# A change to a kernel

A Trainium2 kernel in raw Bass. Each change is traced through the code before it is run; then its result is given, and at the end why.

## The inputs

From the reference program:

~~~python
kernel_name = 'mk_decoder_postln_d1_seqx_r8_1d619e'
~~~

The reference program's inputs, by name, type and shape:

~~~text
x: float32 [4, 256, 128]
ctx_1024: float32 [4, 256, 128]
L0_attn_w_qkv: float32 [128, 384]
L0_attn_b_qkv: float32 [384]
L0_attn_w_out: float32 [128, 128]
L0_attn_b_out: float32 [128]
L0_xattn_Wq: float32 [128, 128]
L0_xattn_bq: float32 [128]
L0_xattn_Wk: float32 [128, 128]
L0_xattn_bk: float32 [128]
L0_xattn_Wv: float32 [128, 128]
L0_xattn_bv: float32 [128]
L0_xattn_Wo: float32 [128, 128]
L0_xattn_bo: float32 [128]
L0_ffn_router_w: float32 [16, 128]
L0_ffn_gate_up_w: float32 [16, 128, 256]
L0_ffn_down_w: float32 [16, 128, 128]
L0_ffn_shared_gate_w: float32 [256, 128]
L0_ffn_shared_up_w: float32 [256, 128]
L0_ffn_shared_down_w: float32 [128, 256]
~~~

## The kernel

This version passes the check below. Parts that the changes do not touch are left out, as marked.

~~~python
from contextlib import ExitStack
import numpy as np
import concourse.bass as bass
from concourse import mybir
F32 = mybir.dt.float32
F32R = mybir.dt.float32r
BF16 = mybir.dt.bfloat16
U32 = mybir.dt.uint32
ALU = mybir.AluOpType
ACT = mybir.ActivationFunctionType
AX = mybir.AxisListType
B, S, D, H, HD = 4, 256, 128, 16, 8
WINDOW = 128
HALF = WINDOW // 2
N_TOK = B * S
P = 128
NT = S // P
E, TOP_K, F = 16, 2, 128
NSH = 2
NE = E + NSH
EPS = 1e-5
SCALE = float(HD) ** -0.5
BAND = P + HALF
MASKED = -1e30
NJ = 2 * B
NPART = 3
KS_ROWS, KT_ROWS = 72, 75
AHEAD = 22
VW = 32
TWO_ONES = 1.0 + 16256.0 / 8388608.0
ONES0, ONES_ROWS = 64, 32
CH = S
CT = CH // P
NC = N_TOK // CH
PT_RING, W_RING = 8, 9
NS = 4
GU_RING = 4
SPLIT0, SPLIT_STEP = 68, 4
POOL_OF_4 = 2
BAND_LAG = 1
W_AHEAD = 8
DOWN_LAG = 6
PART_LAG = 2
LATE_RING = 8
FULL_RING = 6
GU_CH = 2 * 2 * F
MOE0 = NJ * H
EARLY0, EARLY_STEP, EARLY = 105, 1, 23
LAST = MOE0 + NC * NE - EARLY + 14
SPLIT_DOWN0, DOWN_CH = MOE0 - 15, 2
THREE = range(EARLY, NC * NE - 2)
BQ, BK, BV, XQ, XQS, XK, XKS, XV = range(8)
WQ, WQS, WK, WKS, WV, WO = range(6)
def is_local(j):
    return j < B
LOCAL_AT = {"q": -49, "q_hi": -47, "q_mid": -44, "k_stack": -40, "q_stack": -40, "v": -20, "neg_max": -7, "nm_turn": -5, "o_even": 14,
            "o_odd": 18, "norm0": 20, "norm1": 22, "o_turn": 24, "proj": 26, "ln": 27, "y_turn": 29}
CROSS_AT = {"k": -50, "k_hi": -47, "k_mid": -45, "k_stack": -40, "q": -34, "q_hi": -33, "q_mid": -32, "q_stack": -32, "v": -29,
            "neg_max": -7, "nm_turn": -6, "o_even": 13, "o_odd": 18, "norm0": 20, "norm1": 22, "o_turn": 24,
            "proj": 26, "ln": 28, "y_turn": 30, "route": 31, "gates": 33, "w_turn": 35}
BLOCK_AT = {0: {"v": -3}, 1: {"v": -17}, 2: {"q": -55, "q_hi": -53, "q_mid": -50, "k_stack": -45, "q_stack": -45},
            3: {"k_stack": -31, "q_stack": -31}}
LAST_AT = {"o_odd": 16, "norm0": 17, "norm1": 20, "o_turn": 21, "proj": 22, "ln": 25, "y_turn": 26, "route": 28,
           "gates": 36, "w_turn": 41}
MOVED = {("act", "cross", "o_even"): 1, ("act", "cross", "route"): 1, ("act", "last", "o_odd"): 1,
         ("act", "last", "q_hi"): -1, ("dve", "last", "gates"): -1, ("dve", "last", "ln"): -1,
         ("dve", "last", "norm1"): -1}
PV_LAG = 6
WARM = 16
def tasks_at(n, engine="pe"):
    out = []
    for j in range(NJ):
        at = {**(LOCAL_AT if is_local(j) else CROSS_AT), **BLOCK_AT.get(j, {}), **(LAST_AT if j == NJ - 1 else {})}
        kind = "last" if j == NJ - 1 else "local" if is_local(j) else "cross"
        out += [(name, j) for name, d in at.items() if n == H * j + d + MOVED.get((engine, kind, name), 0)]
    return out
STEPS = range(-60, LAST)
A_TASKS = [t for n in STEPS for t in tasks_at(n) if t[0] in ("q", "k", "v", "nm_turn")]
K_ORDER = [j for n in STEPS for name, j in tasks_at(n) if name == ("q" if is_local(j) else "k")]
E_TASKS = [t for n in STEPS for t in tasks_at(n) if t[0] in ("norm0", "norm1", "o_turn", "proj", "y_turn", "route",
                                                             "w_turn")]
def unit_step(m):
    return EARLY0 + EARLY_STEP * m if m < EARLY else MOE0 + m - EARLY
def unit_at(n):
    found = [m for m in range(EARLY) if unit_step(m) == n] if n < MOE0 else [n - MOE0 + EARLY]
    return found[0] if found else None
def weigh_step(g):
    return 4 * g + PV_LAG if g < 4 * NJ - 1 else MOE0
def pool_bands(pair):
    return pair % 4 < POOL_OF_4
def bands_by_pool(pairs):
    return sum(pool_bands(pair) for pair in range(pairs))
TANH_LAST = 127
def expert_order(i):
    return (E + i) if i < NSH else i - NSH
def decoder_layer(nc, t, scratch_parts, scratch_w, out):
    ctx = ExitStack()
    with ctx:
        def sb(name, shape, dt=F32):
            return ctx.enter_context(nc.sbuf_tensor(name, shape, dt))
        def sem(name):
            return ctx.enter_context(nc.semaphore(name))
        def bank(name):
            return ctx.enter_context(nc.psum_tensor(name, [P, 512], F32))
        xT, ctxT = sb("xT", [P, N_TOK]), sb("ctxT", [P, N_TOK])
        x_tok = sb("x_tok", [P, B * NT, D])
        w_attn = sb("w_attn", [P, 4, D])
        w_cross = sb("w_cross", [P, 6, D])
        bias = sb("bias", [P, 8])
        out_bias = sb("out_bias", [P, 2, D])
        cos_t, sin_t = sb("cos_t", [P, S]), sb("sin_t", [P, S])
        ident = sb("ident", [P, P])
        ident_b = sb("ident_b", [P, P], BF16)
        band = sb("band", [P, NT * BAND], BF16)
        iota = sb("iota", [P, E])
        w_router = sb("w_router", [P, E])
        w_gu = sb("w_gu", [P, GU_RING, GU_CH])
        w_gu_hi = sb("w_gu_hi", [P, NE * 2 * F], F32R)
        w_gu_lo = sb("w_gu_lo", [P, NE * 2 * F], F32R)
        w_down = sb("w_down", [P, NE, D])
        half_neg = sb("half_neg", [P, NT])
        full = [sb("q_full", [P, S]), sb("k_full", [P, S])]
        rope = [sb("q_rope", [P, 2, S]), sb("k_rope", [P, 2, S])]
        rest = [sb("q_rest", [P, S]), sb("k_rest", [P, S])]
        parts = [sb("q_parts", [P, NPART, S], BF16), sb("k_parts", [P, NPART, S], BF16)]
        q_stack = [sb(f"q_stack{i}", [P, H, S], BF16) for i in range(NS)]
        k_stack = [sb(f"k_stack{i}", [P, H, S], BF16) for i in range(NS)]
        v_ones = [sb(f"v_ones{i}", [P, NT, H, VW]) for i in range(3)]
        row_max = [sb(f"row_max{i}", [P, NT, H]) for i in range(2)]
        nm_rest = sb("nm_rest", [P, 2, NT, H])
        nm = sb("nm", [P, NT, NPART, H], BF16)
        nm_t = sb("nm_t", [NPART * H, S], BF16)
        probs = sb("probs", [P, PT_RING, NT * S])
        oT = sb("oT", [P, 4, S])
        denom = sb("denom", [P, H])
        o_tok = sb("o_tok", [P, NT, D])
        oT_n = sb("oT_n", [P, S])
        z = sb("z", [P, NT, D])
        stats, mean_var = sb("stats", [P, NT, 6]), sb("mean_var", [P, NT, 2])
        var_eps, rstd = sb("var_eps", [P, NT]), sb("rstd", [P, NT])
        y1 = x_tok
        y1_res = xT[:, :].rearrange("p (n d) -> p n d", d=D)
        y1T = sb("y1T", [P, N_TOK])
        y2 = ctxT[:, :].rearrange("p (n d) -> p n d", d=D)
        y2T = y1T
        y2T_hi, y2T_lo = sb("y2T_hi", [P, N_TOK], F32R), sb("y2T_lo", [P, N_TOK], F32R)
        logits = sb("logits", [P, NT, E])
        top, top_at = sb("top", [P, NT, 8]), sb("top_at", [P, NT, 8], U32)
        top_f = sb("top_f", [P, NT, 8])
        gate_e, gate_s = sb("gate_e", [P, NT, TOP_K]), sb("gate_s", [P, NT, TOP_K])
        pick = sb("pick", [P, NT, E])
        w_full = sb("w_full", [P, NT, E])
        wT = sb("wT", [E, S])
        w_bc = [stack[:, h:h + 2, :].rearrange("p h s -> p (h s)").bitcast(F32)
                for stack, first in ((q_stack[0], 8), (k_stack[0], 4)) for h in range(first, H, 2)]
        downT = w_bc.pop()
        spare = q_stack[0][:, 0:8, :].rearrange("p h s -> p (h s)").bitcast(F32).rearrange("p (a b c) -> p a b c",
                                                                                          a=2, b=2)
        silu, h_raw = spare[:, 0], spare[:, 1]
        h_full = sb("h_full", [P, FULL_RING, CH])
        h_hi, h_lo = [stack[:, :, :].rearrange("p h s -> p (h s)").bitcast(F32R).rearrange("p (r c) -> p r c", c=CH)
                      for stack in (q_stack[3], k_stack[3])]
        routed_down = [stack[:, :, :].rearrange("p h s -> p (h s)").bitcast(F32R).rearrange("p (e d) -> p e d", d=D)
                       for stack in (q_stack[1], k_stack[1])]
        shared_down = [stack[:, 0:2 * NSH, :].rearrange("p h s -> p (h s)").bitcast(F32R).rearrange(
            "p (e d) -> p e d", d=D) for stack in (q_stack[2], k_stack[2])]
        spare = k_stack[0][:, 0:4, :].rearrange("p h s -> p (h s)").bitcast(F32).rearrange("p (a n d) -> p a n d",
                                                                                          a=2, d=D)
        z3, y3 = spare[:, 0], spare[:, 1]
        stats3, mean_var3 = sb("stats3", [P, CT, 6]), sb("mean_var3", [P, CT, 2])
        var_eps3, rstd3 = sb("var_eps3", [P, CT]), sb("rstd3", [P, CT])
        half_neg3 = sb("half_neg3", [P, CT])
        ps_s = [bank("ps_s0"), bank("ps_s1")]
        ps_t = [bank("ps_t0"), bank("ps_t1")]
        ps_o = [bank("ps_o0"), bank("ps_o1")]
        ps_a, ps_e = bank("ps_a"), bank("ps_e")
        ld_first, ld_v, ld_cross, ld_tok = sem("ld_first"), sem("ld_v"), sem("ld_cross"), sem("ld_tok")
        ld_x = sem("ld_x")
        masks_ready = sem("masks_ready")
        ld_gu, ld_route, ld_down = [sem(f"ld_gu{i}") for i in range(GU_RING)], sem("ld_route"), sem("ld_down")
        ones_made, cols_fixed = sem("ones_made"), sem("cols_fixed")
        res_ready = sem("res_ready")
        a_filled, e_filled = sem("a_filled"), sem("e_filled")
        roped = [sem("q_roped"), sem("k_roped")]
        full_ready = [sem("q_full_ready"), sem("k_full_ready")]
        hi_ready = [sem("q_hi"), sem("k_hi")]
        rest_ready = [sem("q_rest_ready"), sem("k_rest_ready")]
        mid_ready = [sem("q_mid_ready"), sem("k_mid_ready")]
        lo_ready = [sem("q_lo"), sem("k_lo")]
        scr_written = [sem("q_scr"), sem("k_scr")]
        stacked = [[sem(f"{x}_stacked{i}") for i in range(NS)] for x in "qk"]
        half_stacked = [sem("q_half_stacked"), sem("k_half_stacked")]
        v_ready = sem("v_ready")
        s_scored, max_ready = sem("s_scored"), sem("max_ready")
        nm_ready, nm_turned = sem("nm_ready"), sem("nm_turned")
        nm_stacked = [sem(f"nm_stacked{i}") for i in range(2)]
        t_scored, exp_done = sem("t_scored"), sem("exp_done")
        banded = sem("banded")
        pv_done, o_out = sem("pv_done"), sem("o_out")
        o_norm, o_turned, z_ready = sem("o_norm"), sem("o_turned"), sem("z_ready")
        var_ready, rstd_ready, y_ready = sem("var_ready"), sem("rstd_ready"), sem("y_ready")
        yT_ready, y2_split = sem("yT_ready"), sem("y2_split")
        y1_res_ready = sem("y1_res_ready")
        logits_ready = sem("logits_ready")
        top_ready, gate_exp, w_ready, wT_ready = sem("top_ready"), sem("gate_exp"), sem("w_ready"), sem("wT_ready")
        w_scr = sem("w_scr")
        w_bc_ready = [sem(f"w_bc_ready{i}") for i in range(W_RING)]
        gu_split = sem("gu_split")
        wd_hi, wd_lo = sem("wd_hi"), sem("wd_lo")
        h_hi_ready, h_lo_ready = sem("h_hi_ready"), sem("h_lo_ready")
        gu_done, silu_done, gu_read = sem("gu_done"), sem("silu_done"), sem("gu_read")
        h_ready, down_done = sem("h_ready"), sem("down_done")
        down_out_T, down_turned = sem("down_out_T"), sem("down_turned")
        var3_ready, rstd3_ready, y3_ready = sem("var3_ready"), sem("rstd3_ready"), sem("y3_ready")
        stored = sem("stored")
        dve_step = sem("dve_step")
        pool_step = sem("pool_step")
        def tok(b):
            return slice(b * S, (b + 1) * S)
        def a_turn(name, j):
            return A_TASKS.index((name, j))
        def e_turn(name, j):
            return E_TASKS.index((name, j))
        def turn_of(side, j):
            return K_ORDER.index(j) if side else j
        def sides_with_q(j):
            return (0, 1) if is_local(j) and j > 1 else (0,)
        def parts_of(side, j):
            if j == 1:
                return probs[:, side, 0:NPART * S // 2].bitcast(BF16).rearrange("p (a s) -> p a s", a=NPART)
            return parts[side]
        def score_of(j, i):
            return i % 8 // 4, 4 * (i // 8) + i % 4
        def q_cols(j, kt):
            return (HALF * kt, BAND) if is_local(j) else (0, S)
        def routed(m):
            return (m // NE) * E + max(0, m % NE - NSH)
        def in_parts(m):
            return m in THREE
        def part_turn(m):
            return m - THREE.start
        def down_part(side, e, count=1):
            part, at = (routed_down, e) if e < E else (shared_down, e - E)
            return part[side][:, at:at + count, :]
        def down_split_at(n):
            k = n - SPLIT_DOWN0
            return k if 0 <= k < NE // DOWN_CH else None
        def full_free(eng, m):
            prev = m - FULL_RING
            if prev >= 0 and in_parts(prev):
                eng.wait_ge(h_lo_ready, part_turn(prev) + 1)
            elif prev >= 0:
                eng.wait_ge(down_done, prev + 1)
        def gu_bank(m):
            return ps_s[m % 2] if m < EARLY else (ps_t + ps_s)[(m - EARLY) % 4]
        def bank_before(m):
            before = [k for k in range(m) if gu_bank(k) is gu_bank(m)]
            return before[-1] if before else None
        def gate_up_of(m):
            return gu_bank(m)[:, 0:CH], gu_bank(m)[:, CH:2 * CH]
        def down_out(c):
            return (ps_a, ps_o[0], ps_o[1], ps_a)[c][:, 0:CT * D]
        def scratch_rows(j, side):
            flat = scratch_parts[j, side].rearrange("a p t -> (a p t)")
            return flat.rearrange("(r n) -> r n", n=H * S)
        def halves(j):
            return (slice(0, H // 2), slice(H // 2, H)) if j == 0 or j >= B else (slice(0, H),)
        def write_q(eng, j):
            eng.wait_ge(lo_ready[0], j + 1)
            eng.wait_ge(mid_ready[0], j + 1)
            dst = scratch_rows(j, 0).rearrange("(a d) (h t) -> a (d h) t", a=NPART, h=H)
            eng.dma_start(dst.rearrange("a p t -> p a t"), parts_of(0, j)[:, :, :]).then_inc(scr_written[0], 16)
        def write_k(eng, j):
            rows = scratch_rows(j, 1).rearrange("(d b) (h t) -> b d h t", b=NPART, h=H)
            for b, ready in enumerate((hi_ready, mid_ready, lo_ready)):
                eng.wait_ge(ready[1], turn_of(1, j) + 1)
                eng.dma_start(rows[b], parts_of(1, j)[:, b, :]).then_inc(scr_written[1], 16)
        def stack_rows(side, j, heads):
            dst = (q_stack, k_stack)[side][j % NS][0:KS_ROWS, heads, :].rearrange("p h t -> p (h t)")
            src = scratch_rows(j, side).rearrange("r (h t) -> r h t", h=H)[:, heads, :].rearrange("r h t -> r (h t)")
            return dst, src
        def stack_sem(side, j, heads):
            return half_stacked[side] if heads.stop < H else stacked[side][j % NS]
        def read_q(eng, j, heads):
            if j >= NS:
                eng.wait_ge(t_scored, H * (j - NS + 1))
            eng.wait_ge(scr_written[0], 16 * (j + 1))
            dst, src = stack_rows(0, j, heads)
            eng.dma_start(dst, src.unsqueeze(1).to_broadcast([NPART * HD, NPART, src.shape[1]])
                          ).then_inc(stack_sem(0, j, heads), 16)
        def read_k(eng, j, heads):
            if j >= NS:
                eng.wait_ge(t_scored, H * (j - NS + 1))
            else:
                eng.wait_ge(ones_made, j + 1)
            eng.wait_ge(scr_written[1], 16 * NPART * (turn_of(1, j) + 1))
            dst, src = stack_rows(1, j, heads)
            rows = NPART * HD
            for a in range(NPART):
                eng.dma_start(dst[rows * a:rows * (a + 1)], src).then_inc(stack_sem(1, j, heads), 16)
        block = ctx.enter_context(nc.Block())
        @block.sync
        def _(sp):
            sp.dma_start(w_attn[:, 0:2], t["w_attn"][:, 0:2]).then_inc(ld_first, 16)
            sp.dma_start(w_attn[:, 2:4], t["w_attn"][:, 2:4]).then_inc(ld_v, 16)
            sp.dma_start(xT[:, S:N_TOK], t["xT"][:, S:N_TOK]).then_inc(ld_x, 16)
            sp.dma_start(x_tok[:], t["x"].rearrange("(n p) d -> p n d", p=P)).then_inc(ld_tok, 16)
            sp.dma_start(out_bias[:], t["out_bias"].partition_broadcast(P)).then_inc(ld_tok, 16)
            for n in STEPS:
                for name, j in tasks_at(n, "sp"):
                    if name == "q_mid" and is_local(j):
                        write_k(sp, j)
                    if name == "q_mid" and j == 1:
                        read_k(sp, 0, halves(0)[1])
                    if name == "q_mid" and j > 1:
                        write_q(sp, j)
                    if name == "k_mid":
                        write_k(sp, j)
                    if name == "k_stack":
                        if j in (2, 3):
                            sp.wait_ge(nm_stacked[j % 2], 16)
                        read_k(sp, j, slice(0, H) if j else halves(0)[0])
                    if name == "q_stack" and j:
                        for heads in halves(j):
                            read_q(sp, j, heads)
                    if name == "q_stack" and j == 2:
                        sp.dma_start(w_cross[:], t["w_cross"]).then_inc(ld_cross, 16)
                        sp.dma_start(ctxT[:], t["ctxT"]).then_inc(ld_cross, 16)
                        sp.dma_start(cos_t[:], t["cos"]).then_inc(ld_cross, 16)
                        sp.dma_start(sin_t[:], t["sin"]).then_inc(ld_cross, 16)
                        sp.dma_start(w_router[:], t["w_router"]).then_inc(ld_route, 16)
                        sp.dma_start(iota[:], t["iota"]).then_inc(ld_route, 16)
                for k in range(NE // 2):
                    if n == SPLIT0 + SPLIT_STEP * (k - GU_RING) + 1:
                        if k >= GU_RING:
                            sp.wait_ge(gu_split, 2 * (k - GU_RING + 1))
                        sp.dma_start(w_gu[:, k % GU_RING, :],
                                     t["w_gu"][:, k * GU_CH:(k + 1) * GU_CH]).then_inc(ld_gu[k % GU_RING], 16)
                        if k == 0:
                            sp.dma_start(w_down[:], t["w_down"]).then_inc(ld_down, 16)
                unit = unit_at(n)
                if unit is not None:
                    for m in (range(W_AHEAD) if unit == 0 else [unit + W_AHEAD - 1]):
                        if m >= NC * NE or m % NE < NSH:
                            continue
                        r = routed(m)
                        c = m // NE
                        sp.wait_ge(w_scr, 16 * (c + 1))
                        if r == 0:
                            sp.wait_ge(t_scored, H * (NJ - 3))
                        if r >= W_RING:
                            prev = r - W_RING
                            sp.wait_ge(h_ready, prev + 1)
                        sp.dma_start(w_bc[r % W_RING],
                                     scratch_w[expert_order(m % NE), c * CH:(c + 1) * CH].partition_broadcast(P)
                                     ).then_inc(w_bc_ready[r % W_RING], 16)
                    for c in range(NC):
                        if unit == NE * (c + 1) + DOWN_LAG + 5:
                            sp.wait_ge(y3_ready, c + 1)
                            sp.dma_start(out[c * CH:(c + 1) * CH, :].rearrange("(n p) d -> p n d", p=P),
                                         y3[:]).then_inc(stored, 16)
            sp.wait_ge(stored, 16 * NC)
        @block.tensor
        def _(pe):
            def first_scores(j, i):
                unit = H * j + i
                qt, pair = score_of(j, i)
                k0, width = q_cols(j, qt)
                dst = ps_s[unit % 2]
                if i == 0 and j == 0:
                    pe.wait_ge(half_stacked[0], 16)
                    pe.wait_ge(half_stacked[1], 16 * NPART)
                if i == 0 and j >= B:
                    pe.wait_ge(half_stacked[0], 16 * (j - B + 2))
                    pe.wait_ge(stacked[1][j % NS], 16 * NPART * (j // NS + 1))
                if i == (0 if 0 < j < B else 8):
                    pe.wait_ge(stacked[0][j % NS], 16 * (j // NS + 1))
                    if j < B:
                        pe.wait_ge(stacked[1][j % NS], 16 * NPART * (j // NS + 1))
                if unit >= 2:
                    pe.wait_ge(max_ready, unit - 1)
                if is_local(j):
                    if unit == 0:
                        pe.wait_ge(masks_ready, 3)
                    pe.matmul(dst[:, 0:2 * width],
                              ident_b[:, :],
                              band[:, qt * BAND:(qt + 1) * BAND].unsqueeze(1).to_broadcast([P, 2, BAND]),
                              start=True, stop=False, skip_group_check=True)
                for k in range(2):
                    h = 2 * pair + k
                    last = pe.matmul(dst[:, k * width:(k + 1) * width],
                                     q_stack[j % NS][0:KS_ROWS, h, qt * P:(qt + 1) * P],
                                     k_stack[j % NS][0:KS_ROWS, h, k0:k0 + width],
                                     start=not is_local(j), stop=True, skip_group_check=True)
                last.then_inc(s_scored, 1)
            def second_scores(j, h):
                unit = H * j + h
                dst = ps_t[unit % 2]
                if h == 0:
                    pe.wait_ge(nm_stacked[j % 2], 16 * (j // 2 + 1))
                if unit >= 2:
                    pe.wait_ge(exp_done, unit - 1)
                width = q_cols(j, 0)[1]
                on_band = is_local(j) and not pool_bands(unit // 2)
                if on_band:
                    pe.matmul(dst[:, 0:NT * width], ident_b[:, :], band[:, :], start=True, stop=False,
                              skip_group_check=True)
                for kt in range(NT):
                    q0 = q_cols(j, kt)[0]
                    last = pe.matmul(dst[:, kt * width:(kt + 1) * width],
                                     k_stack[j % NS][0:KT_ROWS, h, kt * P:(kt + 1) * P],
                                     q_stack[j % NS][0:KT_ROWS, h, q0:q0 + width],
                                     start=not on_band, stop=True, skip_group_check=True)
                last.then_inc(t_scored, 1)
            def weigh_values(j, g):
                pe.wait_ge(exp_done, H * j + 4 * g + 4)
                if is_local(j) and bands_by_pool(2 * (4 * j + g) + 2):
                    pe.wait_ge(banded, bands_by_pool(2 * (4 * j + g) + 2))
                if g == 0:
                    pe.wait_ge(v_ready, j + 1)
                if g % 2 == 0 and j >= 1:
                    pe.wait_ge(o_out, 2 * (j - 1) + g // 2 + 1)
                for kt in range(NT):
                    q0, width = q_cols(j, kt)
                    for c in range(4):
                        h = 4 * g + c
                        col = (g % 2) * S + q0
                        last = pe.matmul(ps_o[g // 2][32 * c:32 * c + VW, col:col + width],
                                         v_ones[j % 3][:, kt, h, :],
                                         probs[:, (H * j + h) % PT_RING, kt * width:(kt + 1) * width],
                                         start=(kt == 0), stop=(kt == NT - 1), skip_group_check=True)
                last.then_inc(pv_done, 1)
            def turn_a(name, j):
                k = a_turn(name, j)
                if k:
                    last, i = A_TASKS[k - 1]
                    if last == "q" and is_local(i):
                        pe.wait_ge(full_ready[0], i + 1)
                        pe.wait_ge(full_ready[1], turn_of(1, i) + 1)
                    elif last == "q":
                        pe.wait_ge(roped[0], i - B + 1)
                    elif last == "k":
                        pe.wait_ge(roped[1], i - B + 1)
                    elif last == "v":
                        pe.wait_ge(v_ready, i + 1)
                    else:
                        pe.wait_ge(nm_turned, i + 1)
            def turn_e(name, j):
                k = e_turn(name, j)
                if k:
                    last, i = E_TASKS[k - 1]
                    if last in ("norm0", "norm1"):
                        pe.wait_ge(o_norm, 2 * i + int(last[-1]) + 1)
                    elif last == "o_turn":
                        pe.wait_ge(o_turned, i + 1)
                    elif last == "proj":
                        pe.wait_ge(z_ready, i + 1)
                    elif last == "y_turn" and is_local(i):
                        pe.wait_ge(yT_ready, i + 1)
                    elif last == "y_turn":
                        pe.wait_ge(y2_split, i - B + 1)
                    elif last == "route":
                        pe.wait_ge(logits_ready, i - B + 1)
                    else:
                        pe.wait_ge(wT_ready, i - B + 1)
            def task(name, j):
                b = j % B
                if name in ("q", "k"):
                    turn_a(name, j)
                    if is_local(j):
                        if j == 0:
                            pe.wait_ge(ld_first, 48)
                        if j == 1:
                            pe.wait_ge(ld_x, 16)
                        pairs = [(w_attn[:, 0, :], xT), (w_attn[:, 1, :], xT)]
                    elif name == "q":
                        pe.wait_ge(yT_ready, b + 1)
                        pairs = [(w_cross[:, WQ, :], y1T), (w_cross[:, WQS, :], y1T)]
                    else:
                        pe.wait_ge(ld_cross, 64)
                        pairs = [(w_cross[:, WK, :], ctxT), (w_cross[:, WKS, :], ctxT)]
                    for k, (w, src) in enumerate(pairs):
                        dst = ps_o[j][:, 0:S] if k and j < 2 else ps_a[:, k * S:(k + 1) * S]
                        last = pe.matmul(dst, w, src[:, tok(b)], start=True, stop=True)
                    last.then_inc(a_filled, 1)
                elif name == "v":
                    turn_a(name, j)
                    if j == 0:
                        pe.wait_ge(ld_v, 16)
                    src, w = (xT, w_attn[:, 2, :]) if is_local(j) else (ctxT, w_cross[:, WV, :])
                    for kt in range(NT):
                        at = b * S + kt * P
                        last = pe.matmul(ps_a[:, kt * D:(kt + 1) * D], src[:, at:at + P], w, start=True, stop=True)
                    last.then_inc(a_filled, 1)
                elif name == "nm_turn":
                    turn_a(name, j)
                    pe.wait_ge(nm_ready, j + 1)
                    for qt in range(NT):
                        last = pe.transpose(ps_a[0:NPART * H, :].bitcast(BF16)[:, qt * P:(qt + 1) * P],
                                            nm[:, qt].rearrange("p a h -> p (a h)"), ident_b[:, :])
                    last.then_inc(a_filled, 1)
                elif name in ("norm0", "norm1"):
                    turn_e(name, j)
                    qt = int(name[-1])
                    pe.wait_ge(o_out, 2 * j + 2)
                    for g in range(4):
                        last = pe.transpose(ps_e[:, g * P:(g + 1) * P], oT[:, g, qt * P:(qt + 1) * P], ident[:, :])
                    last.then_inc(e_filled, 1)
                elif name == "o_turn":
                    turn_e(name, j)
                    for qt in range(NT):
                        last = pe.transpose(ps_e[:, qt * P:(qt + 1) * P], o_tok[:, qt, :], ident[:, :])
                    last.then_inc(e_filled, 1)
                elif name == "proj":
                    turn_e(name, j)
                    w = w_attn[:, 3, :] if is_local(j) else w_cross[:, WO, :]
                    for qt in range(NT):
                        last = pe.matmul(ps_e[:, qt * D:(qt + 1) * D], oT_n[:, qt * P:(qt + 1) * P], w,
                                         start=True, stop=True)
                    last.then_inc(e_filled, 1)
                elif name == "y_turn":
                    turn_e(name, j)
                    pe.wait_ge(y_ready, j + 1)
                    y = y1 if is_local(j) else y2
                    for qt in range(NT):
                        last = pe.transpose(ps_e[:, qt * P:(qt + 1) * P], y[:, b * NT + qt, :], ident[:, :])
                    last.then_inc(e_filled, 1)
                elif name == "route":
                    turn_e(name, j)
                    pe.wait_ge(yT_ready, j + 1)
                    if j == B:
                        pe.wait_ge(ld_route, 32)
                    for qt in range(NT):
                        at = b * S + qt * P
                        last = pe.matmul(ps_e[:, qt * E:(qt + 1) * E], y2T[:, at:at + P], w_router[:, :],
                                         start=True, stop=True)
                    last.then_inc(e_filled, 1)
                elif name == "w_turn":
                    turn_e(name, j)
                    pe.wait_ge(w_ready, b + 1)
                    for qt in range(NT):
                        last = pe.transpose(ps_e[0:E, qt * P:(qt + 1) * P], w_full[:, qt, :], ident[:, :])
                    last.then_inc(e_filled, 1)
            def gate_up(m):
                c, e = m // NE, expert_order(m % NE)
                if m == 0:
                    pe.wait_ge(gu_split, 2 * NE // 2)
                    pe.wait_ge(max_ready, NJ * H)
                if m == EARLY:
                    pe.wait_ge(exp_done, NJ * H)
                if m % NE == 0:
                    pe.wait_ge(y2_split, c + 1)
                if bank_before(m) is not None:
                    pe.wait_ge(gu_read, bank_before(m) + 1)
                for k, dst in enumerate(gate_up_of(m)):
                    col = (2 * e + k) * F
                    for i, (w, y) in enumerate(((w_gu_hi, y2T_hi), (w_gu_hi, y2T_lo), (w_gu_lo, y2T_hi))):
                        last = pe.matmul(dst, w[:, col:col + F], y[:, c * CH:(c + 1) * CH],
                                         start=(i == 0), stop=(i == 2), skip_group_check=True)
                last.then_inc(gu_done, 1)
            def down(m):
                c, e = m // NE, expert_order(m % NE)
                if in_parts(m):
                    pe.wait_ge(h_lo_ready, part_turn(m) + 1)
                elif e < E:
                    pe.wait_ge(h_ready, routed(m) + 1)
                else:
                    pe.wait_ge(gu_read, m + 1)
                if m == THREE.start:
                    pe.wait_ge(wd_lo, NE // DOWN_CH)
                if m == 0:
                    pe.wait_ge(ld_down, 16)
                    pe.wait_ge(nm_turned, NJ)
                if m in (NE, 2 * NE):
                    pe.wait_ge(o_out, 2 * NJ - 2 + m // NE)
                if m == 3 * NE:
                    pe.wait_ge(var3_ready, 1)
                if in_parts(m):
                    hi, lo = h_hi[:, m % LATE_RING, :], h_lo[:, m % LATE_RING, :]
                    products = [(down_part(0, e)[:, 0, :], hi), (down_part(1, e)[:, 0, :], hi),
# ... lines 581 to 587 left out
            def turn_down(c):
                pe.wait_ge(down_out_T, c + 1)
                for k in range(CT):
                    last = pe.transpose(down_out(c)[:, k * P:(k + 1) * P], downT[:, k * P:(k + 1) * P], ident[:, :])
                last.then_inc(down_turned, 1)
            def keep_warm(products):
                pe.wait_ge(masks_ready, 3)
                for _ in range(products):
                    pe.matmul(ps_t[0][:, 0:NT * BAND], ident_b[:, :], band[:, :], start=True, stop=True,
                              skip_group_check=True)
# ... lines 598 to 620 left out
        def _(dve):
            chain = [0]
            def link(ins):
                chain[0] += 1
                ins.then_inc(dve_step, 1)
                dve.wait_ge(dve_step, chain[0])
            def rows_of_ones(i):
                dve.memset(k_stack[i][ONES0:ONES0 + ONES_ROWS].rearrange("p h s -> p (h s)").bitcast(F32),
                           TWO_ONES).then_inc(ones_made, 1)
            rows_of_ones(0)
            rows_of_ones(1)
            for j in range(2):
# ... lines 633 to 644 left out
                dve.tensor_tensor(part[:, 2, :], rest[1][:, :], part[:, 1, :],
                                  ALU.subtract).then_inc(lo_ready[1], 1)
            for i in range(2, NS):
                rows_of_ones(i)
            def maxima(j, i):
                unit = H * j + i
                qt, pair = score_of(j, i)
                width = q_cols(j, 0)[1]
                dve.wait_ge(s_scored, unit + 1)
                if i == 0 and j >= 2:
                    dve.wait_ge(nm_ready, j - 1)
                dve.tensor_reduce(row_max[j % 2][:, qt, 2 * pair:2 * pair + 2],
                                  ps_s[unit % 2][:, 0:2 * width].rearrange("p (k w) -> p k w", k=2),
                                  AX.X, ALU.max).then_inc(max_ready, 1)
# ... lines 659 to 672 left out
            def layer_norm_stats(src, st, mv, ve, tiles, ready):
                for k in range(tiles):
                    last = dve.bn_stats(st[:, k, :], src[:, k, :])
                link(last)
                for k in range(tiles):
                    last = dve.bn_aggr(mv[:, k, :], st[:, k, :])
                link(last)
                dve.tensor_scalar(ve[:, :], mv[:, :, 1], EPS, None, ALU.add).then_inc(ready, 1)
            def task(name, j):
# ... lines 682 to 686 left out
                if name == "neg_max":
                    dve.wait_ge(max_ready, H * (j + 1))
                    if j >= 1:
                        dve.wait_ge(a_filled, a_turn("nm_turn", j - 1) + 1)
                    m = row_max[j % 2]
                    link(dve.tensor_scalar(nm[:, :, 0, :], m[:, :, :], -1.0, None, ALU.mult))
# ... lines 693 to 774 left out
            def hidden_lo(m):
                if in_parts(m):
                    dve.wait_ge(h_hi_ready, part_turn(m) + 1)
                    dve.tensor_tensor(h_lo[:, m % LATE_RING, :], h_full[:, m % FULL_RING, :],
                                      h_hi[:, m % LATE_RING, :].bitcast(F32), ALU.subtract).then_inc(h_lo_ready, 1)
            def down_lo(k):
                e = k * DOWN_CH
                dve.wait_ge(wd_hi, k + 1)
                dve.tensor_tensor(down_part(1, e, DOWN_CH), w_down[:, e:e + DOWN_CH, :],
                                  down_part(0, e, DOWN_CH).bitcast(F32), ALU.subtract).then_inc(wd_lo, 1)
            def last_norm_stats(c):
                dve.wait_ge(down_turned, c + 1)
                if c:
                    dve.wait_ge(y3_ready, c)
                link(dve.tensor_tensor(z3[:, :, :].rearrange("p n d -> p (n d)"), down_out(c),
                                       y2[:, CT * c:CT * (c + 1), :].rearrange("p n d -> p (n d)"), ALU.add))
                layer_norm_stats(z3, stats3, mean_var3, var_eps3, CT, var3_ready)
            def last_norm(c):
                dve.wait_ge(rstd3_ready, c + 1)
                if c:
                    dve.wait_ge(stored, 16 * c)
                for k in range(CT):
                    last = dve.tensor_scalar(y3[:, k, :], z3[:, k, :], mean_var3[:, k, 0:1], rstd3[:, k:k + 1],
                                             ALU.subtract, ALU.mult)
                last.then_inc(y3_ready, 1)
# ... lines 800 to 817 left out
        def _(act):
            act.dma_start(xT[:, tok(0)], t["xT"][:, tok(0)]).then_inc(ld_first, 16)
            act.dma_start(bias[:], t["bias"]).then_inc(ld_first, 16)
            def exponentials(j, h):
                unit = H * j + h
                width = NT * q_cols(j, 0)[1]
                act.wait_ge(t_scored, unit + 1)
                if unit >= PT_RING:
                    act.wait_ge(pv_done, (unit - PT_RING) // 4 + 1)
                act.activation(probs[:, unit % PT_RING, 0:width], ps_t[unit % 2][:, 0:width], ACT.Exp,
                               scale=SCALE).then_inc(exp_done, 1)
            def hi_part(side, j):
                k = turn_of(side, j)
                act.wait_ge(full_ready[side], k + 1)
                if k > 1:
                    act.wait_ge(scr_written[side], (16, 16 * NPART)[side] * k)
                act.activation(parts_of(side, j)[:, 0, :], full[side][:, :], ACT.Copy).then_inc(hi_ready[side], 1)
            def mid_part(side, j):
                act.wait_ge(rest_ready[side], turn_of(side, j) + 1)
                act.activation(parts_of(side, j)[:, 1, :], rest[side][:, :], ACT.Copy).then_inc(mid_ready[side], 1)
            def task(name, j):
                b = j % B
                if name == "q" and is_local(j):
                    act.wait_ge(a_filled, a_turn(name, j) + 1)
                    for side in sides_with_q(j):
# ... lines 843 to 846 left out
                        ins.then_inc(full_ready[side], 1)
                if name == "q_hi":
                    for side in sides_with_q(j):
                        hi_part(side, j)
                if name == "k_hi":
                    hi_part(1, j)
                if name == "q_mid":
                    for side in sides_with_q(j):
                        mid_part(side, j)
                    if j == 0:
                        write_q(act, 0)
                    if j == 1:
                        read_q(act, 0, halves(0)[0])
                        write_q(act, 1)
                        read_q(act, 0, halves(0)[1])
                if name == "k_mid":
                    mid_part(1, j)
                if name == "v":
# ... lines 865 to 869 left out
                    act.activation(v_ones[j % 3][:, :, :, 0:HD],
                                   ps_a[:, 0:NT * D].rearrange("p (n h c) -> p n h c", n=NT, c=HD),
                                   ACT.Copy).then_inc(v_ready, 1)
                if name == "nm_turn":
                    act.wait_ge(a_filled, a_turn(name, j) + 1)
                    if j:
                        act.wait_ge(nm_stacked[(j - 1) % 2], 16 * ((j - 1) // 2 + 1))
                    act.activation(nm_t[:, :], ps_a[0:NPART * H, :].bitcast(BF16)[:, 0:S],
                                   ACT.Copy).then_inc(nm_turned, 1)
                    act.wait_ge(nm_turned, j + 1)
                    if j >= NS:
                        act.wait_ge(t_scored, H * (j - NS + 1))
                    act.dma_start(q_stack[j % NS][KS_ROWS:KT_ROWS, :, :], nm_t[:, :]).then_inc(nm_stacked[j % 2], 16)
                if name in ("o_even", "o_odd"):
                    k = int(name == "o_odd")
# ... lines 885 to 911 left out
            def gate(m):
                act.wait_ge(gu_done, m + 1)
                if m == 0:
                    act.wait_ge(t_scored, H * (NJ - 3))
                if m >= 2:
                    act.wait_ge(gu_read, m - 1)
                if unit_step(m) > TANH_LAST:
                    act.activation(silu[:, m % 2, :], gate_up_of(m)[0], ACT.Silu).then_inc(silu_done, 1)
                else:
                    act.activation(silu[:, m % 2, :], gate_up_of(m)[0], ACT.Tanh, scale=0.5).then_inc(silu_done, 1)
            def hidden_hi(m):
                if in_parts(m):
                    if expert_order(m % NE) < E:
                        act.wait_ge(h_ready, routed(m) + 1)
                    else:
                        act.wait_ge(gu_read, m + 1)
                    if part_turn(m) >= LATE_RING:
                        act.wait_ge(down_done, m - LATE_RING + 1)
                    act.activation(h_hi[:, m % LATE_RING, :], h_full[:, m % FULL_RING, :],
                                   ACT.Copy).then_inc(h_hi_ready, 1)
            def down_hi(k):
                e = k * DOWN_CH
                if k == 0:
                    act.wait_ge(ld_down, 16)
                    act.wait_ge(t_scored, H * (NJ - 2))
                if e == E:
                    act.wait_ge(t_scored, H * (NJ - 1))
                act.activation(down_part(0, e, DOWN_CH), w_down[:, e:e + DOWN_CH, :], ACT.Copy).then_inc(wd_hi, 1)
# ... lines 940 to 958 left out
        def _(pool):
# ... lines 960 to 978 left out
            def fix_columns(i):
                pool.memset(v_ones[i][:, :, :, HD + 1:VW], 0.0)
                pool.memset(v_ones[i][:, :, :, HD:HD + 1], 1.0).then_inc(cols_fixed, 1)
            def split(side, j):
                k = turn_of(side, j)
                pool.wait_ge(hi_ready[side], k + 1)
                if k:
                    pool.wait_ge(lo_ready[side], k)
                    pool.wait_ge(mid_ready[side], k)
                pool.tensor_tensor(rest[side][:, :], full[side][:, :], parts_of(side, j)[:, 0, :],
                                   ALU.subtract).then_inc(rest_ready[side], 1)
            def lo_part(side, j):
                pool.wait_ge(mid_ready[side], turn_of(side, j) + 1)
                pool.wait_ge(rest_ready[side], turn_of(side, j) + 1)
                pool.tensor_tensor(parts_of(side, j)[:, 2, :], rest[side][:, :], parts_of(side, j)[:, 1, :],
                                   ALU.subtract).then_inc(lo_ready[side], 1)
            def sum_rope(side, j):
                pool.wait_ge(roped[side], j - B + 1)
                pool.wait_ge(rest_ready[side], turn_of(side, j))
                pool.tensor_tensor(full[side][:, :], rope[side][:, 0, :], rope[side][:, 1, :],
                                   ALU.add).then_inc(full_ready[side], 1)
            def task(name, j):
# ... lines 1001 to 1003 left out
                if name == "k":
                    sum_rope(1, j)
                if name == "q_hi":
                    for side in sides_with_q(j):
                        split(side, j)
                if name == "k_hi":
                    split(1, j)
                if name == "q_mid":
                    for side in sides_with_q(j):
                        lo_part(side, j)
# ... lines 1014 to 1025 left out
            def split_weights(k):
                cols = slice(k * GU_CH, (k + 1) * GU_CH)
                pool.wait_ge(ld_gu[k % GU_RING], 16 * (k // GU_RING + 1))
                pool.tensor_scalar(w_gu_hi[:, cols], w_gu[:, k % GU_RING, :], 1.0, 0.0, ALU.mult,
                                   ALU.add).then_inc(gu_split, 1)
                pool.wait_ge(gu_split, 2 * k + 1)
                pool.tensor_tensor(w_gu_lo[:, cols], w_gu[:, k % GU_RING, :], w_gu_hi[:, cols].bitcast(F32),
                                   ALU.subtract).then_inc(gu_split, 1)
            def keep_band(pair):
                if not pool_bands(pair):
                    return
                pool.wait_ge(exp_done, 2 * pair + 2)
                at = 2 * pair % PT_RING
                for first, width, base, sign in ((0, HALF, HALF, 1), (HALF, P, 0, -1), (BAND, P, 0, 1),
                                                 (BAND + P, HALF, 0, -1)):
                    cols = probs[:, at:at + 2, first:first + width]
                    last = pool.affine_select(out=cols, in_=cols, compare_op=ALU.is_ge, fill=0.0, base=base,
                                              pattern=[[0, 2], [sign, width]], channel_multiplier=-sign)
                last.then_inc(banded, 1)
            def gated(m):
                if expert_order(m % NE) < E:
                    r = routed(m)
                    pool.wait_ge(gu_read, m + 1)
                    pool.wait_ge(w_bc_ready[r % W_RING], 16 * (r // W_RING + 1))
                    full_free(pool, m)
                    pool.tensor_tensor(h_full[:, m % FULL_RING, :], h_raw[:, m % 2, :], w_bc[r % W_RING],
                                       ALU.mult).then_inc(h_ready, 1)
# ... lines 1053 to 1080 left out
    def by_dim(w):
        return w.reshape(w.shape[:-1] + (H, HD)).swapaxes(-1, -2).reshape(w.shape)
    def swap_halves(w):
        s = w.shape
        return by_dim(w.reshape(s[:-1] + (H, 2, HD // 2))[..., ::-1, :].reshape(s))
# ... lines 1086 to 1106 left out
def _tables():
    inv_freq = (1.0 / 10000.0 ** (np.arange(0, HD, 2, dtype=np.float32) / np.float32(HD))).astype(np.float32)
    angle = np.arange(S, dtype=np.float32)[None, :] * inv_freq[:, None]
    cos, sin = np.cos(angle).astype(np.float32), np.sin(angle).astype(np.float32)
    return {
        "cos": np.repeat(np.concatenate([cos, cos]), H, axis=0),
        "sin": np.repeat(np.concatenate([-sin, sin]), H, axis=0),
        "iota": np.tile(np.arange(E, dtype=np.float32), (P, 1)),
    }
def kernel(**inputs):
# ... lines 1117 to 1121 left out
    t = {n: nc.dram_tensor(n + "_dram", a.shape, _mybir.dt.from_np(a.dtype), kind="ExternalInput").ap()
         for n, a in arrays.items()}
    scratch_parts = nc.dram_tensor("scratch_parts", [NJ, 2, NPART, P, S], _mybir.dt.bfloat16).ap()
    scratch_w = nc.dram_tensor("scratch_w", [E, N_TOK], _mybir.dt.float32).ap()
    out = nc.dram_tensor("out_dram", [N_TOK, D], _mybir.dt.float32, kind="ExternalOutput").ap()
# ... lines 1127 to 1130 left out
~~~

## The check

Each version is built for the chip and then run in the instruction-level simulator with its race detector on. The run must end, and the outputs must be finite and agree with the reference within bounds. A version can fail by a data race, a semaphore race, a deadlock, NaN or inf, wrong values, a read of memory that it has not written, or a refusal by the build. The simulator fills memory that was never written with NaN and refuses most reads of bytes that still belong to an earlier tile.

## Change 1, to the kernel above

~~~diff
--- before.py
+++ after.py
@@ -58,8 +58,8 @@
 CROSS_AT = {"k": -50, "k_hi": -47, "k_mid": -45, "k_stack": -40, "q": -34, "q_hi": -33, "q_mid": -32, "q_stack": -32, "v": -29,
             "neg_max": -7, "nm_turn": -6, "o_even": 13, "o_odd": 18, "norm0": 20, "norm1": 22, "o_turn": 24,
             "proj": 26, "ln": 28, "y_turn": 30, "route": 31, "gates": 33, "w_turn": 35}
-BLOCK_AT = {0: {"v": -3}, 1: {"v": -17}, 2: {"q": -55, "q_hi": -53, "q_mid": -50, "k_stack": -45, "q_stack": -45},
-            3: {"k_stack": -31, "q_stack": -31}}
+BLOCK_AT = {0: {"v": 1, "nm_turn": -7}, 1: {"v": -13}, 2: {"q": -55, "q_hi": -53, "q_mid": -50, "k_stack": -45, "q_stack": -45},
+            3: {"q": -45, "q_hi": -43, "q_mid": -40, "k_stack": -31, "q_stack": -31}}
 LAST_AT = {"o_odd": 16, "norm0": 17, "norm1": 20, "o_turn": 21, "proj": 22, "ln": 25, "y_turn": 26, "route": 28,
            "gates": 36, "w_turn": 41}
 MOVED = {("act", "cross", "o_even"): 1, ("act", "cross", "route"): 1, ("act", "last", "o_odd"): 1,
@@ -190,6 +190,7 @@
         scr_written = [sem("q_scr"), sem("k_scr")]
         stacked = [[sem(f"{x}_stacked{i}") for i in range(NS)] for x in "qk"]
         half_stacked = [sem("q_half_stacked"), sem("k_half_stacked")]
+        half_stacked_1 = [sem("q_half_stacked_1"), sem("k_half_stacked_1")]
         v_ready = sem("v_ready")
         s_scored, max_ready = sem("s_scored"), sem("max_ready")
         nm_ready, nm_turned = sem("nm_ready"), sem("nm_turned")
@@ -264,7 +265,7 @@
             flat = scratch_parts[j, side].rearrange("a p t -> (a p t)")
             return flat.rearrange("(r n) -> r n", n=H * S)
         def halves(j):
-            return (slice(0, H // 2), slice(H // 2, H)) if j == 0 or j >= B else (slice(0, H),)
+            return (slice(0, H // 2), slice(H // 2, H)) if j < 2 or j >= B else (slice(0, H),)
         def write_q(eng, j):
             eng.wait_ge(lo_ready[0], j + 1)
             eng.wait_ge(mid_ready[0], j + 1)
@@ -280,7 +281,9 @@
             src = scratch_rows(j, side).rearrange("r (h t) -> r h t", h=H)[:, heads, :].rearrange("r h t -> r (h t)")
             return dst, src
         def stack_sem(side, j, heads):
-            return half_stacked[side] if heads.stop < H else stacked[side][j % NS]
+            if heads.stop < H:
+                return (half_stacked_1 if j == 1 else half_stacked)[side]
+            return stacked[side][j % NS]
         def read_q(eng, j, heads):
             if j >= NS:
                 eng.wait_ge(t_scored, H * (j - NS + 1))
@@ -319,9 +322,11 @@
                     if name == "k_stack":
                         if j in (2, 3):
                             sp.wait_ge(nm_stacked[j % 2], 16)
-                        read_k(sp, j, slice(0, H) if j else halves(0)[0])
+                        read_k(sp, j, halves(j)[0] if j < 2 else slice(0, H))
                     if name == "q_stack" and j:
                         for heads in halves(j):
+                            if j == 1 and heads.stop == H:
+                                read_k(sp, 1, heads)
                             read_q(sp, j, heads)
                     if name == "q_stack" and j == 2:
                         sp.dma_start(w_cross[:], t["w_cross"]).then_inc(ld_cross, 16)
@@ -367,13 +372,14 @@
                 qt, pair = score_of(j, i)
                 k0, width = q_cols(j, qt)
                 dst = ps_s[unit % 2]
-                if i == 0 and j == 0:
-                    pe.wait_ge(half_stacked[0], 16)
-                    pe.wait_ge(half_stacked[1], 16 * NPART)
+                if i == 0 and j < 2:
+                    half = half_stacked_1 if j else half_stacked
+                    pe.wait_ge(half[0], 16)
+                    pe.wait_ge(half[1], 16 * NPART)
                 if i == 0 and j >= B:
                     pe.wait_ge(half_stacked[0], 16 * (j - B + 2))
                     pe.wait_ge(stacked[1][j % NS], 16 * NPART * (j // NS + 1))
-                if i == (0 if 0 < j < B else 8):
+                if i == (0 if 1 < j < B else 8):
                     pe.wait_ge(stacked[0][j % NS], 16 * (j // NS + 1))
                     if j < B:
                         pe.wait_ge(stacked[1][j % NS], 16 * NPART * (j // NS + 1))
~~~

### Trace

1. The hunks, in order.
 - `BLOCK_AT`: block 0 `v` goes from -3 to 1 and `nm_turn` from -5 to -7. Block 1 `v` goes from -17 to -13. Block 3 gets `q` -45, `q_hi` -43, `q_mid` -40 in place of -49, -47, -44. This touches `A_TASKS`, `K_ORDER`, ps_a and the parts, rest and full buffers.
 - New semaphores `half_stacked_1` (q and k).
 - `halves(1)` now gives two halves.
 - `stack_sem` picks `half_stacked_1` for the first half of block 1.
 - SP: `k_stack` of block 1 reads only heads 0-7. Its `q_stack` reads q half 0, k half 1, q half 1.
 - PE `first_scores`: block 1 waits on its halves at i = 0 and on `stacked` at i = 8.

2. Does the order of ps_a users change? Old steps: q0 -49, q1 -33, q2 -23, nm_turn0 -5, v0 -3, v1 -1, q3 -1, nm_turn1 11, v2 12, k4 14. New steps: q0 -49, q1 -33, q2 -23, nm_turn0 -7, v0 1, v1 3, q3 3, nm_turn1 11, v2 12, k4 14. At step 3 j = 1 precedes j = 3. The order is identical, so every `a_turn` value and `turn_a` predecessor stays. `K_ORDER` remains 0, 1, 2, 3, then k4 onward. E tasks are untouched.

3. Is v0 late for its reader? `weigh_step(0)` is 6, and it waits `v_ready` >= 1. PE issues v0 at step 1 after `nm_turned` >= 1, which Act gives at step -7. Act's v0 at step 1 waits only for a_filled, apart from lines left out at 865-869. v1 on PE at step 3 waits `v_ready` >= 1, and q3 waits `v_ready` >= 2, given by Act's v1, which comes before Act's q3 in the same step. Block 1's first weighing is at 4*4+6 = 22. No cycle arises.

4. Can block 3's later split hang? Act's `hi_part` at step 5 waits `scr_written` >= 48 (q) and >= 144 (k). These are the writes of blocks 0, 1 and 2, the last issued by SP at 32-50 = -18. Pool `split` at 5 waits hi_ready 4, lo_ready 3 and mid_ready 3, all from block 2 or from Act at 5. Act `mid_part` at 8 waits rest_ready from Pool at 5. Pool `lo_part` at 8 waits Act's `mid_part` at 8.
 Act's exponential of unit 8 needs `pv_done` 1, hence PE's step 6 and `banded` 2, hence `keep_band(1)`, which needs exp_done 4. With `BAND_LAG` 1 that should sit before Pool's step 8, though its placing is left out. SP writes block 3 at 8 and reads it back at 17. k4's `hi_part` at 17 waits for 192, which includes write_k(3). `sum_rope(1, 4)` waits rest_ready 4, from Pool at 5. These close.

5. Are the probs slots that serve as parts of block 1 still protected? `parts_of(side, 1)` is probs slots 0 and 1, which exponentials 0 and 1 overwrite. Act's `hi_part` of block 2 at 32-53 = -21 already waited `scr_written` 32 and 96, covering both writes of block 1. That placing is unchanged.

6. Block 1's stack counts. At step -24 SP runs `read_k(1, 0:8)`: three DMAs to `half_stacked_1[1]`, 48. Then q half 0 gives `half_stacked_1[0]` 16. k half 1 gives `stacked[1][1]` 48, and q half 1 gives `stacked[0][1]` 16. PE at i = 0 waits 16 and 48. At i = 8 it waits `16 * (1 // 4 + 1)` = 16 and 48. Each value is the full sum of everything issued to that semaphore so far, so the Trainium skill's DMA page (only the full increment means all data landed) is met.

7. Could another block's increments meet those waits? Block 5 shares index 1. Its q and k reads wait `t_scored` >= 32, after block 1's second scores, which follow PE's waits. Its targets are 32 for q and 96 for k; block 1 supplied 16 and 48, and block 5 adds 16 and 48. `half_stacked[0]` for j >= 4 expects 16*(j-2): 32 at j = 4, from blocks 0 and 4. Block 1 does not increment it, thanks to the new pair. Had it shared, the count would be wrong; it does not.

8. Do the first eight scores touch only landed heads? `score_of`: i = 0..7 gives pairs 0..3, heads 0-7. i = 8..15 gives pairs 4..7, heads 8-15. `heads.stop` is 8, so the halves agree. Second scores come later on PE, after the i = 8 waits.

9. Are the sources and the ones rows ordered? Each `read_k(1)` waits `ones_made` >= 2 and `scr_written[1]` >= 96, while write_k(2) is issued only at -18, later on SP. `read_q(1)` waits 32, from Act's write_q(0) and write_q(1). write_q(2) is at -18 on the same SP queue, after these waits. So no later write can fill a count early. Rows 72-74 of k keep the memset ones; rows 72-74 of q come by `nm_stacked`.

10. Is SP blocked in a new way? `k_stack(2)` at -13 waits `nm_stacked[0]` 16, from Act at -7. That needs block 0's scores, whose stacks are issued by -28. `k_stack(3)` at 17 waits nm_stacked[1], from Act's step 11. No SP work needed earlier sits behind them: block 3's write at 8 follows -13, and no earlier consumer exists.

11. nm_turn0 at -7 equals the step of neg_max. PE then waits `nm_ready` 1, which needs `max_ready` 16, hence PE's own score unit 15. With `AHEAD = 22` the likely step of unit 15 is 15-22 = -7 as well. If PE ran tasks before scores within a step, PE would wait on itself forever. The step loop is left out (598-620). DVE's neg_max at -7 likewise needs its own maximum of unit 15, so on DVE with the same lead the score part must come before the tasks. That suggests the same order for PE, but no printed line shows it. Open, and not a fault on the printed lines.

12. Act's side of nm_turn0: its DMA writes q_stack[0] rows 72-74, while first scores read rows 0-71; nothing overlaps. nm_t's next writer waits nm_stacked. Space: no SBUF or PSUM is added, and two more semaphores on roughly a hundred stay under the 256 on the core, of which some are reserved.

13. Weighing. Counts, halves and shared indices agree, and the A order is unchanged. The riskiest new access is PE reading heads 8-15 of block 1, closed by the waits at `i == (0 if 1 < j < B else 8)`. The remaining risk is a deadlock at PE step -7 if tasks precede scores there; next, a slip in an unseen Pool placing. A pass is forecast.

Verdict before the run: it passes the check (chance of passing: 77 in 100).

### Result

The version passed the check. It also gave the right result on a Trainium2 chip.

## Why change 1 passed

A near version failed with a semaphore race:

~~~text
SemaphoreRace: SP (I-81) increments semaphore 140:k_half_stacked from 48 to 64 and is not ordered after PE (I-454)'s wait for it >= 48, which can be met by SP (I-65) (incremented it to 16), SP (I-66) (incremented it to 32), SP (I-67) (incremented it to 48) and also by SP (I-66) (incremented it to 32), SP (I-67) (incremented it to 48) and this update: on hardware the wait may pass after either.
~~~

From that version to this one:

~~~diff
--- before.py
+++ after.py
@@ -191,4 +191,5 @@
         stacked = [[sem(f"{x}_stacked{i}") for i in range(NS)] for x in "qk"]
         half_stacked = [sem("q_half_stacked"), sem("k_half_stacked")]
+        half_stacked_1 = [sem("q_half_stacked_1"), sem("k_half_stacked_1")]
         v_ready = sem("v_ready")
         s_scored, max_ready = sem("s_scored"), sem("max_ready")
@@ -281,5 +282,7 @@
             return dst, src
         def stack_sem(side, j, heads):
-            return half_stacked[side] if heads.stop < H else stacked[side][j % NS]
+            if heads.stop < H:
+                return (half_stacked_1 if j == 1 else half_stacked)[side]
+            return stacked[side][j % NS]
         def read_q(eng, j, heads):
             if j >= NS:
@@ -371,8 +374,9 @@
                 dst = ps_s[unit % 2]
                 if i == 0 and j < 2:
-                    pe.wait_ge(half_stacked[0], 16 * (j + 1))
-                    pe.wait_ge(half_stacked[1], 16 * NPART * (j + 1))
+                    half = half_stacked_1 if j else half_stacked
+                    pe.wait_ge(half[0], 16)
+                    pe.wait_ge(half[1], 16 * NPART)
                 if i == 0 and j >= B:
-                    pe.wait_ge(half_stacked[0], 16 * (j - B + 3))
+                    pe.wait_ge(half_stacked[0], 16 * (j - B + 2))
                     pe.wait_ge(stacked[1][j % NS], 16 * NPART * (j // NS + 1))
                 if i == (0 if 1 < j < B else 8):
~~~

The easiest place to break is the half-stack counting. PE starts block 0's first scores after `pe.wait_ge(half[1], 16 * NPART)`, that is 48. SP issues block 1's first k half with nothing that orders it after that wait of PE: `read_k` at j = 1 waits only `ones_made` and `scr_written[1]`.

In the near version block 1's half shared `half_stacked`. The message shows it: I-81 raises `k_half_stacked` from 48 to 64, unordered after PE's I-454 wait for 48. I-66, I-67 and I-81 could meet that wait without I-65, so one row group of block 0's k stack might not have landed. I-454 is likely block 0's wait, the only one for 48 there; I-81 is likely block 1's first k DMA.

Here `return (half_stacked_1 if j == 1 else half_stacked)[side]` gives block 1 its own pair. `k_half_stacked` then gets only block 0's 48, since the later k reads end at H. `half_stacked[0]` next rises with block 4, whose `read_q` first waits `t_scored` >= 16, past PE's block 0 waits. The rule comes from the message and the Trainium skill's DMA page: two DMAs in flight on one semaphore can fill each other's count.

The trace in hindsight. Steps 6 and 7 decided it: 48 and 16 are the full sums on block 1's semaphores, and block 5 adds to `stacked` only after `t_scored` >= 32. Step 7 says that with sharing "the count would be wrong"; that holds for unchanged waits, but the near version had raised its waits to `16 * NPART * (j + 1)` and `j - B + 3` and still raced, so the deeper reason is order, which the step did not state. Step 11 stayed open on the left-out step loop and a guess at `AHEAD`; the completed run settles that no deadlock arises there. Step 4 also rested on unseen placing of `keep_band`, and step 3 on left-out lines of Act's `v`; the pass settles both for this version.

To carry over. When a load is split so that another block's DMAs may signal an existing semaphore, check that each new increment is ordered after every earlier wait on it, or that its DMA is issued only after a wait for the full count of the DMAs which that earlier wait counts, so that they are not in flight together; raising the later wait values does not protect the earlier wait.
